# A change to a kernel

A Trainium2 kernel in raw Bass for eight cores. Each change is traced through the code before it is run; then its result is given, and at the end why.

## The inputs

From the reference program:

~~~python
kernel_name = 'mk_sandwich_d1_jaxref_1024_deebfe'
def setup_inputs(seed: int = 0):
    np.random.seed(seed)
    _w = jnp.asarray
    def _L0_attn_setup():
        import jax, jax.numpy as jnp
        import numpy as np
        NUM_HEADS = 16
        HIDDEN = 1024
        HEAD_DIM = HIDDEN // NUM_HEADS
        def _split_heads(x):
            b, s, d = x.shape
            return x.reshape(b, s, NUM_HEADS, HEAD_DIM).transpose(0, 2, 1, 3)
        key = jax.random.key(seed)
        ks = jax.random.split(key, 9)
        B, S, D = (2, 2048, HIDDEN)
        scale = 1.0 / np.sqrt(D)
        inp = {'X': jax.random.normal(ks[0], (B, S, D), dtype=jnp.float32), 'Wq': jax.random.normal(ks[1], (D, D), dtype=jnp.float32) * scale, 'bq': jnp.zeros((D,), dtype=jnp.float32), 'Wk': jax.random.normal(ks[2], (D, D), dtype=jnp.float32) * scale, 'bk': jnp.zeros((D,), dtype=jnp.float32), 'Wv': jax.random.normal(ks[3], (D, D), dtype=jnp.float32) * scale, 'bv': jnp.zeros((D,), dtype=jnp.float32), 'Wo': jax.random.normal(ks[4], (D, D), dtype=jnp.float32) * scale, 'bo': jnp.zeros((D,), dtype=jnp.float32)}
        return inp
    _L0_attn_in = _L0_attn_setup()
    def _L0_ffn_setup():
        import jax, jax.numpy as jnp
        import numpy as np
        DIM = 1024
        HIDDEN = 3072
        SCALE = 1.0 / 127.0
        def _dequant(w_int, dtype):
            return w_int.astype(dtype) * jnp.asarray(SCALE, dtype)
        key = jax.random.key(seed)
        k_x, k_g, k_u, k_d = jax.random.split(key, 4)
        x = jax.random.normal(k_x, (4, 2048, DIM), dtype=jnp.float32)
        w_gate = jax.random.randint(k_g, (HIDDEN, DIM), -127, 128, dtype=jnp.int32)
        w_up = jax.random.randint(k_u, (HIDDEN, DIM), -127, 128, dtype=jnp.int32)
        w_down = jax.random.randint(k_d, (DIM, HIDDEN), -127, 128, dtype=jnp.int32)
        return {'x': x, 'w_gate': w_gate, 'w_up': w_up, 'w_down': w_down}
    _L0_ffn_in = _L0_ffn_setup()
    _d = {
        "L0_attn_X": _L0_attn_in["X"],
        "L0_attn_Wq": _L0_attn_in["Wq"],
        "L0_attn_bq": _L0_attn_in["bq"],
        "L0_attn_Wk": _L0_attn_in["Wk"],
        "L0_attn_bk": _L0_attn_in["bk"],
        "L0_attn_Wv": _L0_attn_in["Wv"],
        "L0_attn_bv": _L0_attn_in["bv"],
        "L0_attn_Wo": _L0_attn_in["Wo"],
        "L0_attn_bo": _L0_attn_in["bo"],
        "L0_ffn_w_gate": _L0_ffn_in["w_gate"],
        "L0_ffn_w_up": _L0_ffn_in["w_up"],
        "L0_ffn_w_down": _L0_ffn_in["w_down"],
    }
    _x0 = _d["L0_attn_X"]
    _d["L0_attn_X"] = jax.random.normal(jax.random.fold_in(jax.random.key(seed), 1), (8, 2048, 1024), dtype=_x0.dtype)
    del _x0
    return _d
~~~

## The kernel

This version passes the check below. Parts that the changes do not touch are left out, as marked.

~~~python
import numpy as np
import ml_dtypes
import concourse.bass as bass
import concourse.mybir as mybir
from concourse.bass_utils import run_bass_kernel_spmd
F32 = mybir.dt.float32
BF16 = mybir.dt.bfloat16
I32 = mybir.dt.int32
AF = mybir.ActivationFunctionType
ALU = mybir.AluOpType
AX = mybir.AxisListType
S = 2048
D = 1024
FF = 3072
NJ = S // 128
NB = S // 512
ND = D // 128
NHC = FF // 128
EPS = 1e-5
EPS_F = EPS * 127.0 ** 4
QSCALE = 0.125
UNITS = []
GROUP_END = {}
GROUP_BEGIN = {}
# ... lines 25 to 34 left out
NU = len(UNITS)
PER_PAIR = NU // ND
def is_diag(u):
    return UNITS[u][2] >= 4 * UNITS[u][1]
def fill_of(c):
    pieces = []
    if c < ND - 1:
# ... lines 42 to 55 left out
        for t, p in sorted(placed, key=lambda x: x[0]):
            if p[0] in ("qk", "v"):
                out.append((t, p))
                if p[-1] == 3:
                    out += [(t, h) for h in held]
                    held = []
            elif out and out[-1][1][0] in ("qk", "v") and out[-1][1][-1] != 3:
                held.append(p)
            else:
                out.append((t, p))
        return out
    for j in range(4):
        for h in range(2):
            for i in range(4):
                pieces.append(("wo", j, h, i))
            if h == 1:
                pieces.append(("lnz", j))
                if j >= 1:
                    pieces.append(("lnx", j - 1))
                if j >= 2:
                    pieces.append(("sq", j - 2))
    return [(0.60 + 0.39 * (i + 1) / len(pieces), p) for i, p in enumerate(pieces)]
PRE_AT = {}
for _i in range(4):
    PRE_AT[3 * PER_PAIR + 10 + 8 * _i] = ("x", _i)
    PRE_AT[7 * PER_PAIR + 4 + 6 * _i] = ("x", 4 + _i)
PRE_AT[5 * PER_PAIR + 20] = ("gu", 2)
PRE_AT[7 * PER_PAIR + 28] = ("gu", 0)
PRE_AT[7 * PER_PAIR + 34] = ("gu", 3)
def opening_walk():
    yield ("t", 0)
# ... lines 87 to 117 left out
def attention_walk():
    due = {}
    for c in range(ND):
# ... lines 121 to 124 left out
        done = 0.0
        for i in range(0, PER_PAIR, 2):
            u = lo + i
            done += cost[i] + cost[i + 1]
            yield ("score", u)
            yield ("score", u + 1)
            if u >= 1 and is_diag(u - 1):
                yield ("mask", u - 1)
            if u >= 4:
                yield ("av", u - 4)
                yield ("av", u - 3)
                if u - 3 in GROUP_END:
                    g = GROUP_END[u - 3]
                    yield ("fin", g)
                    due.setdefault(u + 6, []).append(("recip", g))
                    due.setdefault(u + 14, []).append(("scale", g))
            if is_diag(u):
                yield ("mask", u)
            for ev in due.pop(u, []):
                yield ev
            while todo and todo[0][0] <= done / total + 1e-9:
                yield todo.pop(0)[1]
            if u in PRE_AT:
                yield ("pre", u)
    if is_diag(NU - 1):
        yield ("mask", NU - 1)
    for u in range(NU - 4, NU):
        yield ("av", u)
    yield ("fin", GROUP_END[NU - 1])
    left = [ev for u in sorted(due) for ev in due[u]]
    for ev in left:
        yield ev
GU_ORDER = [(hc, si) for si in range(NB) for hc in (0, 2, 3, 1)]
NPL = len(GU_ORDER)
ST_ORDER = ([(hc, pr) for hc in range(4, NHC - 3) for pr in range(2)]
            + [(hc, pr) for pr in range(2) for hc in range(NHC - 3, NHC)])
NST = len(ST_ORDER)
ST_FIRST = {}
ST_LAST = {}
PAIR_LAST = {}
for _n, (_hc, _pr) in enumerate(ST_ORDER):
    ST_FIRST.setdefault(_hc, _n)
    ST_LAST[_hc] = _n
    PAIR_LAST[_pr] = _n
SUM_AT = {ST_FIRST[_hc - 2] + 1: _hc for _hc in range(6, NHC - 2)}
DIFF_AT = {ST_FIRST[_hc - 1]: _hc for _hc in range(6, NHC - 2)}
SUM_AT.update({ST_FIRST[NHC - 5]: NHC - 2, ST_FIRST[NHC - 4]: NHC - 1})
DIFF_AT.update({ST_FIRST[NHC - 4] + 1: NHC - 2, ST_FIRST[NHC - 3]: NHC - 1})
SUM_COUNT = {_hc: _i + 1 for _i, _hc in enumerate([4, 5] + [SUM_AT[_n] for _n in sorted(SUM_AT)])}
SUM_SLOT = {_hc: 3 if _hc == NHC - 2 else (_hc - 4) % 3 for _hc in range(4, NHC)}
SUM_SLOT[NHC - 1] = SUM_SLOT[NHC - 5]
RAW_SLOT = dict(zip(range(4, NHC), [0, 1, 2, 3, 4, 0, 1, 2, 3, 4, 0, 1, 2, 0, 1, 3, 4, 2, 0, 1]))
RAW_USE = {}
RAW_AT = {}
for _hc in range(4, NHC):
    _prior = [_o for _o in range(4, _hc) if RAW_SLOT[_o] == RAW_SLOT[_hc]]
    RAW_USE[_hc] = len(_prior) + 1
    if _prior:
        RAW_AT[ST_LAST[_prior[-1]] + 1] = _hc
WD_GROUPS = [6, 6, 8, 4]
WD_GROUP = [g for g, size in enumerate(WD_GROUPS) for _ in range(size)]
def post_walk():
    n = 0
    def wo(j):
        for h in range(2):
            for i in range(4):
                yield ("wo", j, h, i)
        yield ("lnz", j)
        yield ("lnx", j - 1)
        yield ("sq", j - 1)
    yield ("sq", 2)
    yield ("yn", 0)
    yield ("yn", 1)
    yield from wo(4)
    yield ("recip", 31)
    yield ("t2", 0)
    yield ("t2", 1)
    yield ("yn", 2)
    yield ("yn", 3)
    for h in range(2):
        for i in range(4):
            yield ("wo", 5, h, i)
    yield ("t2", 2)
    yield ("t2", 3)
    yield ("lnz", 5)
    yield ("lnx", 4)
    yield ("sq", 4)
    yield ("yn", 4)
    for i in range(4):
        yield ("wo", 6, 0, i)
    yield ("gu", 0)
    for i in range(4):
        yield ("wo", 6, 1, i)
    yield ("lnz", 6)
    yield ("lnx", 5)
    yield ("sq", 5)
    yield ("scale", 31)
    n = 1
    for j in range(7, NJ):
        yield ("t2", j - 3)
        yield ("yn", j - 2)
        for h in range(2):
            for i in range(4):
                yield ("wo", j, h, i)
        yield ("lnz", j)
        yield ("lnx", j - 1)
        if j < NJ - 1:
            yield ("sq", j - 1)
        yield ("gu", n)
        n += 1
    yield ("sq", NJ - 2)
    yield ("t2", NJ - 3)
    yield ("yn", NJ - 2)
    yield ("lnx", NJ - 1)
    yield ("cmb", 0, 0)
    yield ("gu", n)
    yield ("sq", NJ - 1)
    yield ("t2", NJ - 2)
    yield ("yn", NJ - 1)
    yield ("cmb", 0, 1)
    yield ("cmb", 0, 2)
    n += 1
    yield ("gu", n)
    yield ("t2", NJ - 1)
    n += 1
    yield ("cmb", 0, 3)
    yield ("cmb", 0, 4)
    for i in range(3):
        yield ("gu", n)
        yield ("cmb", 1, i)
        n += 1
    yield ("gu", n)
    yield ("cmb", 1, 3)
    yield ("cmb", 1, 4)
    for n in range(NST):
        yield ("st", n)
def full_walk():
    for ev in attention_walk():
        if ev not in (("recip", 31), ("scale", 31)):
            yield ev
    yield from post_walk()
def build_program():
    nc = bass.Bass("TRN2", target_bir_lowering=False)
    dX = nc.dram_tensor("x", [S, D], F32, kind="ExternalInput").ap()
    dWqk = nc.dram_tensor("wqk", [ND, 128, 2048], F32, kind="ExternalInput").ap()
    dWv = nc.dram_tensor("wv", [2, 128, 4096], F32, kind="ExternalInput").ap()
    dWo = nc.dram_tensor("wo", [ND, 128, 1024], F32, kind="ExternalInput").ap()
    dBq = nc.dram_tensor("bqr", [128, ND], F32, kind="ExternalInput").ap()
    dBk = nc.dram_tensor("bkr", [128, ND], F32, kind="ExternalInput").ap()
    dBv = nc.dram_tensor("bvr", [128, D], F32, kind="ExternalInput").ap()
    dBo = nc.dram_tensor("bor", [128, D], F32, kind="ExternalInput").ap()
    dWgu = nc.dram_tensor("wgu", [NHC, 128, 2048], I32, kind="ExternalInput").ap()
    dWd = nc.dram_tensor("wd", [NHC, 128, 1024], I32, kind="ExternalInput").ap()
    dCst = nc.dram_tensor("consts", [128, 640], BF16, kind="ExternalInput").ap()
    dY = nc.dram_tensor("y", [S, D], F32, kind="ExternalOutput").ap()
    dDen = nc.dram_tensor("den", [32, 2, 512], F32, kind="Internal").ap()
    dInv = nc.dram_tensor("inv", [32, 2, 512], F32, kind="Internal").ap()
    dX1 = nc.dram_tensor("x1", [S, D], F32, kind="Internal").ap()
    base = (nc.sbuf_base + 63) // 64 * 64
    at = {}
    top = base
    for name, size in (("v", 49152), ("q", 32768), ("k", 8192), ("wqk", 12288), ("xt", 32768),
                       ("wv", 8192), ("xn", 4096), ("p", 8192), ("oab", 12288), ("r", 4096), ("q2", 8192),
                       ("xs", 16384), ("bv", 4096), ("bo", 4096), ("cst", 1280),
                       ("stg", 2048), ("junk", 2048), ("small", 2496)):
        at[name] = top
        top += size
    assert top <= nc.sbuf_usable_end, top
    def sbuf(name, cols, dtype, where, plus=0):
        return nc.alloc_sbuf_tensor_at(name, [128, cols], dtype, offset=at[where] + plus)
    s_v = sbuf("s_v", 24576, BF16, "v")
    s_q = sbuf("s_q", 16384, BF16, "q")
    s_k = sbuf("s_k", 4096, BF16, "k")
    s_wqk = sbuf("s_wqk", 6144, BF16, "wqk")
    s_xt = sbuf("s_xt", 16384, BF16, "xt")
    s_wv = sbuf("s_wv", 4096, BF16, "wv")
    s_p = sbuf("s_p", 6144, BF16, "xn")
    s_oab = sbuf("s_oab", 3072, F32, "oab")
    s_r = sbuf("s_r", 1024, F32, "r")
    s_q2 = sbuf("s_q2", 4096, BF16, "q2")
    s_xs = sbuf("s_xs", 4096, F32, "xs")
    s_xn = sbuf("s_xn", 2048, BF16, "xn")
    s_bv = sbuf("s_bv", 1024, F32, "bv")
    s_bo = sbuf("s_bo", 1024, F32, "bo")
    s_cst = sbuf("s_cst", 640, BF16, "cst")
    s_stg = sbuf("s_stg", 1024, BF16, "stg")
    s_junk = sbuf("s_junk", 1024, BF16, "junk")
    s_small = sbuf("s_small", 624, F32, "small")
    s_x0 = sbuf("s_x0", 6144, F32, "p")
    s_h = sbuf("s_h", 49152, BF16, "v")
    s_gp = [sbuf("s_gp0", 2048, BF16, "k"), sbuf("s_gp1", 2048, BF16, "k", 4096),
            sbuf("s_gp2", 2048, BF16, "bv"), sbuf("s_gp3", 2048, BF16, "wqk", 4096)]
    s_wr = [sbuf("s_wr0", 2048, BF16, "xs"), sbuf("s_wr1", 2048, BF16, "xs", 4096),
            sbuf("s_wr2", 2048, BF16, "wqk", 8192), sbuf("s_wr3", 2048, BF16, "k"),
            sbuf("s_wr4", 2048, BF16, "k", 4096)]
    s_wn = [sbuf("s_wn0", 1536, BF16, "q2"), sbuf("s_wn1", 1536, BF16, "q2", 3072),
            sbuf("s_wn2", 1536, BF16, "bo"), sbuf("s_wn3", 1536, BF16, "xs", 8192)]
    s_m3 = [sbuf("s_m30", 512, F32, "xn"), sbuf("s_m31", 512, F32, "bv", 2048)]
    s_m4 = [sbuf("s_m40", 512, F32, "xn", 2048), sbuf("s_m41", 512, F32, "junk")]
    s_m1 = [sbuf("s_m10", 512, F32, "bv"), sbuf("s_m11", 512, F32, "q2", 6144)]
    s_g11 = [sbuf("s_g110", 512, BF16, "xn"), sbuf("s_g111", 512, BF16, "bv", 2048)]
    s_xc = sbuf("s_xc", 12288, BF16, "p")
    s_xy = sbuf("s_xy", 4096, F32, "xt", 16384)
    s_xa = sbuf("s_xa", 4096, F32, "xt", 16384)
    s_xb = sbuf("s_xb", 8192, F32, "v", 16384)
    s_z = sbuf("s_z", 2048, F32, "q2")
    s_wdt = [sbuf("s_wd%d" % i, 1024, BF16, w, off) for i, (w, off) in enumerate(
        [("xs", 12288 + 2048 * k) for k in range(2)] + [("wv", 2048 * k) for k in range(4)]
        + [("xt", 2048 * k) for k in range(8)]
        + [("p", 2048 * k) for k in range(8)] + [("xs", 8192 + 2048 * k) for k in range(2)])]
    IDT = s_cst[:, 0:128]
    MASK2 = s_cst[:, 128:384]
    ONES = s_cst[:, 384:512]
    NEG8 = s_cst[:, 512:640]
    bq = s_small[:, 0:8]
    bk = s_small[:, 8:16]
    nB = s_small[:, 16:24]
    mx1 = s_small[:, 24:40]
    ca = s_small[:, 40:56]
    mhalf = s_small[:, 56:57]
    bst = s_small[:, 64:64 + 48]
    agg = s_small[:, 112:112 + 8]
# ... lines 347 to 353 left out
    ps = nc.alloc_psum_tensor("ps", [128, 4096], F32)
    def bank(i):
        return ps[:, 512 * i:512 * (i + 1)]
    def two(i):
        return ps[:, 512 * i:512 * (i + 2)]
# ... lines 359 to 374 left out
    m_gs = [sem("gu_raw_in%d" % i) for i in range(5)]
    m_wd = [sem("wd_in%d" % i) for i in range(len(WD_GROUPS))]
    m_den = [sem("den_stored%d" % i) for i in range(3)]
    m_dt = [sem("den_spread%d" % i) for i in range(2)]
# ... lines 379 to 411 left out
    m_ze = sem("z_out")
    m_x1 = sem("x1_out")
    m_nm = sem("x1_mean")
    m_sqs = sem("x1_sq")
# ... lines 416 to 424 left out
    m_ws = sem("w_sum")
# ... lines 426 to 436 left out
    def xt(si, kc, lo, n):
        o = 4096 * si + 512 * kc + lo
        return s_xt[:, o:o + n]
    def xt_tile(j):
        return s_xt[:, 4096 * (j // 4):4096 * (j // 4 + 1)].rearrange(
            "p (c n) -> p c n", c=ND)[:, :, 128 * (j % 4):128 * (j % 4 + 1)]
    def q_at(c):
        return s_q[:, S * c:S * (c + 1)]
    def k_at(c):
        return s_k[:, S * (c % 2):S * (c % 2 + 1)]
    def v_at(j, c):
        return s_v[:, 192 * (ND * j + c):192 * (ND * j + c + 1)]
    def wqk_at(c, w):
        o = 2048 * (c % 3) + (0 if w == "q" else 1024)
        return s_wqk[:, o:o + 1024]
    def wo_at(c):
        if c < 4:
            return s_wv[:, 1024 * c:1024 * (c + 1)]
        if c < 6:
            return s_wqk[:, 4096 + 1024 * (c - 4):4096 + 1024 * (c - 3)]
        return s_wqk[:, 1024 * (c - 6):1024 * (c - 5)]
    def p_at(u):
        return s_p[:, 1024 * (u % 6):1024 * (u % 6 + 1)]
    def oab(g, i):
        o = 1024 * (g % 3) + 512 * i
        return s_oab[:, o:o + 512]
    def r_at(g):
        return s_r[:, 512 * (g % 2):512 * (g % 2 + 1)]
    def x_at(j):
        return s_xy[:, 1024 * (j % 4):1024 * (j % 4 + 1)]
    def x_blk(pr, name):
        si = 2 * pr
        if name in ("b11", "s7"):
            o = 4096 * si + (2048 if name == "s7" else 0)
        elif name in ("s6", "b22"):
            o = 4096 * (si + 1) + (2048 if name == "b22" else 0)
        else:
            o = 6144 * pr + 2048 * ("s1", "s3", "s4").index(name)
            return s_xc[:, o:o + 2048]
        return s_xt[:, o:o + 2048]
    def gp_at(hc, which, kc):
        o = (0, 1024)[kc // 4] if which == "gate" else (1536, 512)[kc // 4]
        return s_gp[hc][:, o + 128 * (kc % 4):o + 128 * (kc % 4 + 1)]
    def w_blk(hc, name):
        if name in ("w5", "w2", "w1"):
            o = 512 * ("w5", "w2", "w1").index(name)
            return s_wn[SUM_SLOT[hc]][:, o:o + 512]
        o = 512 * ("a11", "a22", "w7", "w6").index(name)
        return s_wr[RAW_SLOT[hc]][:, o:o + 512]
    def x0_at(j):
        k = j % 10
        return s_x0[:, 1024 * k:1024 * (k + 1)] if k < 6 else s_xs[:, 1024 * (k - 6):1024 * (k - 5)]
    def x2_at(j):
        if j < 4:
            return s_xs[:, 1024 * j:1024 * (j + 1)]
        if j < 8:
            return s_xa[:, 1024 * (j - 4):1024 * (j - 3)]
        return s_xb[:, 1024 * (j - 8):1024 * (j - 7)]
    def xn_at(j):
        return s_xn[:, 1024 * (j % 2):1024 * (j % 2 + 1)]
    def z_at(j):
        return s_z[:, 1024 * (j % 2):1024 * (j % 2 + 1)]
    def h_at(hc, lo, n):
        return s_h[:, S * hc + lo:S * hc + lo + n]
    def bst_at(j, h):
        return bst[:, 12 * (j % 4) + 6 * h:12 * (j % 4) + 6 * h + 6]
    def mean_at(j):
        return agg[:, 2 * (j % 4):2 * (j % 4) + 1]
    def var_at(j):
        return agg[:, 2 * (j % 4) + 1:2 * (j % 4) + 2]
    def lncell(j, i):
        return lnc[:, 16 * (j % 4) + i:16 * (j % 4) + i + 1]
    VE0 = NJ
    def pe_prog(pe):
        bank_free = {}
        n = {"qk": 0, "v": 0, "nrm": 0, "f": 0, "wo": 0, "t": 0}
        def claim(b):
            if b in bank_free:
                pe.wait_ge(*bank_free.pop(b))
        def fbank():
            return 6 + n["f"] % 2
        def v_piece(half, j, i, b):
            if i == 0:
                claim(b)
                pe.wait_ge(m_wv, 16 * (half + 1))
            for kc in (2 * i, 2 * i + 1):
                m = pe.matmul(bank(b), xt(j // 4, kc, 128 * (j % 4), 128),
                              s_wv[:, 512 * kc:512 * (kc + 1)], start=(kc == 0), stop=(kc == ND - 1))
            if i == 3:
                m.then_inc(m_vp, 1)
                n["v"] += 1
                bank_free[b] = (m_ve, n["v"])
        def qk_piece(w, c, si, i, b):
            if i == 0:
                claim(b)
                pe.wait_ge(m_wqk[c % 3], 16 * (c // 3 + 1))
            for kc in (2 * i, 2 * i + 1):
                m = pe.matmul(bank(b), wqk_at(c, w)[:, 128 * kc:128 * (kc + 1)], xt(si, kc, 0, 512),
                              start=(kc == 0), stop=(kc == ND - 1))
            if i == 3:
                m.then_inc(m_qp, 1)
                n["qk"] += 1
                bank_free[b] = (m_q0, n["qk"]) if c == 0 else (m_qe, n["qk"] - 8)
        def norms(w, c, b):
            i = 2 * c + (w == "k")
            claim(b)
            pe.wait_ge(m_sq, 7 + i if c == 0 else 4 * (i + 1))
            for si in range(NB):
                m = pe.matmul(bank(b)[32 * si:32 * (si + 1), :], ONES[:, 0:32],
                              s_q2[:, 2048 * (i % 2) + 512 * si:2048 * (i % 2) + 512 * (si + 1)],
                              start=True, stop=True, tile_position=(0, 32 * si),
                              skip_group_check=True)
            m.then_inc(m_np, 1)
            bank_free[b] = (m_nx, i + 1)
        def bound_row(c, b):
            claim(b)
            pe.wait_ge(m_nx, 2 * c + 2)
            for i in range(2):
                m = pe.matmul(bank(b)[0:1, 128 * i:128 * (i + 1)],
                              qkmb[:, 4 * (c % 2) + 2 * i:4 * (c % 2) + 2 * i + 1], IDT,
                              start=True, stop=True, skip_group_check=True)
            m.then_inc(m_tp, 1)
            bank_free[b] = (m_tx, c + 1)
        def bound_bias(c, b):
            claim(b)
            pe.wait_ge(m_be, c + 1)
            pe.matmul(bank(b)[:, 0:1], NEG8[0:1, :], rowb[:, c:c + 1], start=True, stop=True,
                      skip_group_check=True).then_inc(m_bp, 1)
            bank_free[b] = (m_nb, c + 1)
        def transposes(src, b, done):
            dst = bank(b).bitcast(BF16)
            for c in range(ND):
                m = pe.transpose(dst[:, 128 * c:128 * (c + 1)], src[:, 128 * c:128 * (c + 1)], IDT)
            m.then_inc(done, 1)
        def tail_t(j):
            b = 4 + j % 2
            claim(b)
            pe.wait_ge(m_yn, j + 1)
            transposes(xn_at(j), b, m_yt)
            bank_free[b] = (m_yc, j + 1)
# ... lines 577 to 600 left out
        for ev in full_walk():
# ... lines 602 to 620 left out
            elif ev[0] == "av":
# ... lines 622 to 630 left out
                for i in range(2):
                    if u in GROUP_BEGIN and g > 0:
                        pe.wait_ge((m_oa, m_ob)[i], g)
                    elif u in GROUP_BEGIN:
# ... lines 635 to 655 left out
            elif ev[0] == "wo":
                j, h, i = ev[1:]
                if j == 4 and h == 0 and i == 0:
                    for b in range(4):
                        bank_free[b] = (m_ex, NU)
# ... lines 661 to 663 left out
                if i == 0:
                    claim(b)
                    if h == 0 and j % 4 == 0:
                        pe.wait_ge(m_on, 2 * (28 + j // 4 + 1))
                    if j == 0 and h == 0:
                        for k in range(3):
                            pe.wait_ge(m_wo[k], 16)
                for c in (2 * i, 2 * i + 1):
                    m = pe.matmul(bank(b), q_at(c)[:, 128 * j:128 * (j + 1)],
                                  wo_at(c)[:, 512 * h:512 * (h + 1)],
                                  start=(c == 0), stop=(c == ND - 1))
                if i == 3:
                    m.then_inc(m_op, 1)
                    bank_free[b] = (m_ze, 2 * j + h + 1)
            elif ev[0] == "t2":
                if ev[1] < NJ - 1:
                    tail_t(ev[1])
            elif ev[0] == "gu":
                k = ev[1]
                hc, si = GU_ORDER[k]
                bg = 6 if k < 12 else 2 * (k % 4)
                pe.wait_ge(m_gu[hc], 16)
                if hc == 0:
                    pe.wait_ge(m_yc, 4 * si + 4)
                claim(bg)
                for kc in range(ND):
                    m = pe.matmul(bank(bg), gp_at(hc, "gate", kc),
                                  xt(si, kc, 0, 512), start=(kc == 0), stop=(kc == ND - 1))
                m.then_inc(m_gp, 1)
                bank_free[bg] = (m_si, k + 1)
                if k == 11:
                    tail_t(NJ - 1)
                claim(bg + 1)
                for kc in range(ND):
                    m = pe.matmul(bank(bg + 1), gp_at(hc, "up", kc),
                                  xt(si, kc, 0, 512), start=(kc == 0), stop=(kc == ND - 1))
                m.then_inc(m_up, 1)
                bank_free[bg + 1] = (m_h, k + 1)
            elif ev[0] == "st":
                n_ = ev[1]
                hc, pr = ST_ORDER[n_]
                b0 = 4 * (n_ % 2)
                if n_ == ST_FIRST[hc]:
                    pe.wait_ge(m_ws, 2 * SUM_COUNT[hc])
                    pe.wait_ge(m_wf, hc - 3)
                if n_ < 2:
                    pe.wait_ge(m_xk, 5 * (n_ + 1))
                    for b in range(b0, b0 + 4):
                        claim(b)
                else:
                    pe.wait_ge(m_hs, 2 * (n_ - 1))
                def product(w, x, b, first, last):
                    for i in range(4):
                        m = pe.matmul(bank(b0 + b), w_blk(hc, w)[:, 128 * i:128 * (i + 1)],
                                      x_blk(pr, x)[:, 512 * i:512 * (i + 1)],
                                      start=(first and i == 0), stop=(last and i == 3),
                                      skip_group_check=True)
                    m.then_inc(m_sp, 1)
                product("a11", "s3", 0, True, False)
                product("a22", "s4", 1, True, False)
                product("w1", "s1", 2, True, False)
                product("w6", "s6", 3, True, True)
                pe.wait_ge(m_mc, 3 * n_ + 1)
                product("w5", "b22", 0, False, True)
                pe.wait_ge(m_mc, 3 * n_ + 2)
                product("w2", "b11", 1, False, True)
                pe.wait_ge(m_mc, 3 * n_ + 3)
                product("w7", "s7", 2, False, True)
        def down(hc, j, h):
            m = pe.matmul(bank(2 * (j % 4) + h), h_at(hc, 128 * j, 128),
                          s_wdt[hc][:, 512 * h:512 * (h + 1)],
                          start=(hc == 0), stop=(hc == NHC - 1), skip_group_check=True)
            if hc == NHC - 1:
                m.then_inc(m_dp, 1)
        pe.wait_ge(m_wd[0], 16 * WD_GROUPS[0])
        pe.wait_ge(m_hs, 2 * (NST - 1))
        for hc in range(6):
            for j in range(2):
                for h in range(2):
                    down(hc, j, h)
        pe.wait_ge(m_hs, 2 * NST)
        for hc in range(6):
            for h in range(2):
                down(hc, 2, h)
        pe.wait_ge(m_wd[1], 16 * WD_GROUPS[1])
        for hc in range(6, 12):
            for j in range(3):
                for h in range(2):
                    down(hc, j, h)
        pe.wait_ge(m_wd[2], 16 * WD_GROUPS[2])
        for j in range(3):
            for hc in range(12, NHC):
                if j == 0 and hc == 20:
                    pe.wait_ge(m_wd[3], 16 * WD_GROUPS[3])
                for h in range(2):
                    down(hc, j, h)
        for j in range(3, NJ):
            if j >= 4:
                pe.wait_ge(m_y, j - 3)
            for h in range(2):
                for hc in range(NHC):
                    down(hc, j, h)
    def act_prog(act):
        act.dma_start(s_cst[:], dCst).then_inc(m_cst, 16)
        act.dma_start(bq, dBq).then_inc(m_bias, 16)
        act.dma_start(bk, dBk).then_inc(m_bias, 16)
        def qk0_out(w, si, k):
            act.wait_ge(m_qp, k + 1)
            if k == 0:
                act.wait_ge(m_bias, 32)
            dst = (q_at if w == "q" else k_at)(0)[:, 512 * si:512 * (si + 1)]
            act.activation(dst, bank(6 + k % 2), AF.Identity,
                           bias=(bq if w == "q" else bk)[:, 0:1], scale=1.0).then_inc(m_q0, 1)
        def xn_out(t):
            act.wait_ge(m_rs, t + 1)
            if t >= 2:
                act.wait_ge(m_xt, t - 1)
            act.activation(xn_at(t), x0_at(t), AF.Identity, bias=lncell(t, 2),
                           scale=lncell(t, 1)).then_inc(m_xn, 1)
        xn_out(0)
        xn_out(1)
        q0 = 0
        for ev in opening_walk():
            if ev[0] == "t":
                j = ev[1]
                act.wait_ge(m_xt, j + 1)
                act.copy(xt_tile(j), bank(4 + j % 2).bitcast(BF16)[:, 0:1024].rearrange(
                    "p (c n) -> p c n", c=ND)).then_inc(m_xc, 1)
                if j + 2 < NJ:
                    xn_out(j + 2)
            elif ev[0] == "qk":
                qk0_out(ev[1], ev[2], q0)
                q0 += 1
        def bound(c):
            act.wait_ge(m_tx, c + 1)
            act.activation(Bw[:, 16 + c:17 + c], Bw[:, 2 * c:2 * c + 1], AF.Ln, bias=0.0,
                           scale=Bw[:, 2 * c + 1:2 * c + 2]).then_inc(m_bl, 1)
            act.wait_ge(m_bl, c + 1)
            act.activation(rowb[:, c:c + 1], Bw[:, 16 + c:17 + c], AF.Exp, bias=0.0,
                           scale=0.5).then_inc(m_be, 1)
        bound(0)
        def silu11(n_):
            act.wait_ge(m_cb, 4 * n_ + 4)
            act.activation(s_g11[n_ % 2][:], s_m4[n_ % 2][:], AF.Silu, bias=0.0,
                           scale=1.0 / 127.0).then_inc(m_s11, 1)
        for ev in full_walk():
            if ev[0] == "score":
                u = ev[1]
                c, b, kt, off, w = UNITS[u]
                act.wait_ge(m_sc, u + 1)
                if u >= 6:
                    act.wait_ge(m_av, u - 5)
                if u == 0:
                    act.wait_ge(m_xt, NJ)
                if u % PER_PAIR == 0:
                    act.wait_ge(m_nb, c + 1)
                src = two(2 * (u % 2)).rearrange("p (i n) -> p i n", i=2)[:, :, 0:w]
                dst = p_at(u).rearrange("p (i n) -> p i n", i=2)[:, :, 0:w]
                act.activation(dst, src, AF.Exp, bias=nB[:, c:c + 1], scale=QSCALE).then_inc(m_ex, 1)
            elif ev[0] == "fin":
                g = ev[1]
                act.wait_ge(m_av, G_LAST[g] + 1)
                if g >= 3:
                    act.wait_ge(m_den[g % 3], 32 * (g // 3))
                    act.wait_ge(m_on, 2 * (g - 2))
                act.copy(oab(g, 1), bank(5)).then_inc(m_ob, 1)
            elif ev[0] == "bnd":
                bound(ev[1])
            elif ev[0] == "sq":
                j = ev[1]
                act.wait_ge(m_x1, j + 1)
                act.wait_ge(m_nm, j + 1)
                if j >= 1:
                    act.wait_ge(m_sqs, j)
                act.activation(s_junk[:], x2_at(j), AF.Square, bias=lncell(j, 8), scale=1.0,
                               accum_out=lncell(j, 11)).then_inc(m_sqs, 1)
            elif ev[0] == "yn":
                j = ev[1]
                if j == 0:
                    act.wait_ge(m_av, NU)
                act.wait_ge(m_rb, j + 1)
                if j >= 2:
                    act.wait_ge(m_yt, j - 1)
                act.activation(xn_at(j), x2_at(j), AF.Identity, bias=lncell(j, 10),
                               scale=lncell(j, 9)).then_inc(m_yn, 1)
            elif ev[0] == "t2":
# ... lines 850 to 854 left out
                act.copy(xt_tile(j), bank(4 + j % 2).bitcast(BF16)[:, 0:1024].rearrange(
                    "p (c n) -> p c n", c=ND)).then_inc(m_yc, 1)
            elif ev[0] == "gu":
                k = ev[1]
                bg = 6 if k < 12 else 2 * (k % 4)
# ... lines 860 to 886 left out
    def dve_prog(v):
        n = {"bs": 0, "var": 0, "qk": 0, "v": 0, "gr": 0}
        def stats(src, j, ready=None):
            for h in range(2):
                if ready is not None:
                    v.wait_ge(*ready[h])
                v.bn_stats(bst_at(j, h), src[:, 512 * h:512 * (h + 1)]).then_inc(m_bs, 1)
                n["bs"] += 1
            v.wait_ge(m_bs, n["bs"])
            v.bn_aggr(agg[:, 2 * (j % 4):2 * (j % 4) + 2],
                      bst[:, 12 * (j % 4):12 * (j % 4) + 12]).then_inc(m_var, 1)
            n["var"] += 1
        def v_out(half, j, b):
            n["v"] += 1
            v.wait_ge(m_vp, n["v"])
            dst = s_v[:, 192 * (ND * j + 4 * half):192 * (ND * j + 4 * half + 4)].rearrange(
                "p (c n) -> p c n", n=192)
            src = bank(b).rearrange("p (c i n) -> p c i n", c=4, i=2)
            bias = s_bv[:, 512 * half:512 * (half + 1)].rearrange("p (c i n) -> p c i n", c=4, i=2)
            v.tensor_tensor(dst[:, :, 0:64], src[:, :, 0, :], bias[:, :, 0, :], ALU.add)
            v.tensor_tensor(dst[:, :, 128:192], src[:, :, 1, :], bias[:, :, 1, :],
                            ALU.add).then_inc(m_ve, 1)
        def norm_max(w, c):
            i = 2 * c + (w == "k")
            v.wait_ge(m_np, i + 1)
            col = 4 * (c % 2) + 2 * (w == "k")
            v.reduce_max(qkmb[:, col:col + 1], bank(fb()), axis=AX.X).then_inc(m_nx, 1)
        def bound_max(c):
            v.wait_ge(m_tp, c + 1)
            v.reduce_max(Bw[:, 2 * c:2 * c + 2],
                         bank(fb())[0:1, 0:256].rearrange("p (i n) -> p i n", i=2),
                         axis=AX.X).then_inc(m_tx, 1)
        def bound_out(c):
            v.wait_ge(m_bp, c + 1)
            v.tensor_copy(nB[:, c:c + 1], bank(fb())[:, 0:1]).then_inc(m_nb, 1)
        fills = [8]
        def fb():
            return 6 + fills[0] % 2
        def w_sums(hc):
            wr, wn = s_wr[RAW_SLOT[hc]], s_wn[SUM_SLOT[hc]]
            v.wait_ge(m_gs[RAW_SLOT[hc]], 16 * RAW_USE[hc])
            prior = [o for o in range(4, hc) if SUM_SLOT[o] == SUM_SLOT[hc]]
            if prior:
                v.wait_ge(m_sp, 7 * (ST_LAST[prior[-1]] + 1))
            v.tensor_tensor(wn[:, 0:1024], wr[:, 0:1024], wr[:, 1024:2048], ALU.add).then_inc(m_ws, 1)
            v.tensor_tensor(wn[:, 1024:1536], wr[:, 0:512], wr[:, 512:1024], ALU.add).then_inc(m_ws, 1)
        def w_differences(hc):
            wr = s_wr[RAW_SLOT[hc]]
            v.wait_ge(m_ws, 2 * SUM_COUNT[hc])
            v.tensor_tensor(wr[:, 1024:1536], wr[:, 1024:1536], wr[:, 512:1024], ALU.subtract)
            v.tensor_tensor(wr[:, 1536:2048], wr[:, 1536:2048], wr[:, 0:512], ALU.subtract).then_inc(m_wf, 1)
# ... lines 938 to 955 left out
        v_out(0, 14, 2)
        bound_out(0)
        fills[0] += 1
        v_out(0, 15, 3)
        zdone = 0
        for ev in full_walk():
            if ev[0] == "mask":
                u = ev[1]
                v.wait_ge(m_ex, u + 1)
                blk = p_at(u).rearrange("p (i n) -> p i n", i=2)[:, :, 0:128]
                v.tensor_tensor(blk, blk, MASK2.rearrange("p (i n) -> p i n", i=2),
                                ALU.mult).then_inc(m_mk, 1)
            elif ev[0] == "qk":
                w, c, si, i = ev[1:]
                if i == 3:
                    n["qk"] += 1
                    v.wait_ge(m_qp, 8 + n["qk"])
                    if w == "k" and si == 0 and c >= 2:
                        v.wait_ge(m_sc, PER_PAIR * (c - 1))
                    dst = (q_at if w == "q" else k_at)(c)[:, 512 * si:512 * (si + 1)]
                    v.tensor_scalar(dst, bank(fb()), (bq if w == "q" else bk)[:, c:c + 1], None,
                                    ALU.add).then_inc(m_qe, 1)
                    fills[0] += 1
            elif ev[0] == "v":
                half, j, i = ev[1:]
                if i == 3:
                    v_out(half, j, fb())
                    fills[0] += 1
            elif ev[0] == "nrm":
                norm_max(ev[1], ev[2])
                fills[0] += 1
            elif ev[0] == "bnd":
                bound_max(ev[1])
                fills[0] += 1
            elif ev[0] == "bias":
                bound_out(ev[1])
                fills[0] += 1
            elif ev[0] == "fin":
                g = ev[1]
                v.wait_ge(m_av, G_LAST[g] + 1)
                if g >= 3:
                    v.wait_ge(m_den[g % 3], 32 * (g // 3))
                    v.wait_ge(m_on, 2 * (g - 2))
                v.tensor_copy(oab(g, 0), bank(4)).then_inc(m_oa, 1)
            elif ev[0] == "recip":
                g = ev[1]
                v.wait_ge(m_dt[g % 2], 16 * (g // 2 + 1))
                if g >= 2:
                    v.wait_ge(m_is[g % 2], 16 * (g // 2))
                v.reciprocal(tinv[:, 8 * (g % 2):8 * (g % 2) + 8],
                             tden[:, 8 * (g % 2):8 * (g % 2) + 8]).then_inc(m_rc, 1)
            elif ev[0] == "scale":
                g = ev[1]
                c, b = g // 4, g % 4
                v.wait_ge(m_ib[g % 2], 32 * (g // 2 + 1))
                v.wait_ge(m_ob, g + 1)
                for i in range(2):
                    r = slice(64 * i, 64 * i + 64)
                    v.tensor_tensor(q_at(c)[r, 512 * b:512 * (b + 1)], oab(g, i)[r, :],
                                    r_at(g)[r, :], ALU.mult).then_inc(m_on, 1)
            elif ev[0] == "wo":
                j, h, i = ev[1:]
                if i == 3:
                    bk_ = (6 if j < 4 else 2 * (j % 2)) + h
                    v.wait_ge(m_op, 2 * j + h + 1)
                    if j >= 2 and h == 0:
                        v.wait_ge(m_x1, j - 1)
                    if j == 0 and h == 0:
                        v.wait_ge(m_bo, 16)
                    v.tensor_tensor(z_at(j)[:, 512 * h:512 * (h + 1)], bank(bk_),
                                    s_bo[:, 512 * h:512 * (h + 1)], ALU.add).then_inc(m_ze, 1)
            elif ev[0] == "lnz":
                j = ev[1]
                if j >= 4:
                    v.wait_ge(m_rb, j - 3)
                stats(z_at(j), j, [(m_ze, 2 * j + 1), (m_ze, 2 * j + 2)])
            elif ev[0] == "lnx":
                j = ev[1]
                v.wait_ge(m_rs, NJ + j + 1)
                v.wait_ge(m_x2[j], 16)
                v.scalar_tensor_tensor(x2_at(j), z_at(j), lncell(j, 1), x2_at(j), ALU.mult,
                                       ALU.add).then_inc(m_x1, 1)
            elif ev[0] == "gu":
                k = ev[1]
                hc, si = GU_ORDER[k]
                bg = 6 if k < 12 else 2 * (k % 4)
                v.wait_ge(m_si, k + 1)
                v.wait_ge(m_up, k + 1)
                v.tensor_tensor(h_at(hc, 512 * si, 512), s_stg[:, 512 * (k % 2):512 * (k % 2 + 1)],
                                bank(bg + 1), ALU.mult).then_inc(m_h, 1)
                if k == 12:
                    w_sums(4)
                    w_differences(4)
                if k == 14:
                    w_sums(5)
                    w_differences(5)
            elif ev[0] == "cmb":
                pr, i = ev[1:]
                si = 2 * pr
                b11, b21 = xt(si, 0, 0, 2048), xt(si, 4, 0, 2048)
                b12, b22 = xt(si + 1, 0, 0, 2048), xt(si + 1, 4, 0, 2048)
                if i == 0:
                    v.wait_ge(m_yc, 8 * (pr + 1))
                if i == 3:
                    v.wait_ge(m_up, 8 * (pr + 1))
                    v.wait_ge(m_xk, 5 * pr + 3)
                out, a, b_, op = ((x_blk(pr, "s1"), b11, b22, ALU.add),
                                  (x_blk(pr, "s3"), b12, b22, ALU.subtract),
                                  (x_blk(pr, "s4"), b21, b11, ALU.subtract),
                                  (x_blk(pr, "s6"), b12, b11, ALU.add),
                                  (x_blk(pr, "s7"), b21, b22, ALU.add))[i]
                v.tensor_tensor(out, a, b_, op).then_inc(m_xk, 1)
            elif ev[0] == "st":
                n_ = ev[1]
                hc, pr = ST_ORDER[n_]
                b0, e, lo = 4 * (n_ % 2), n_ % 2, 1024 * pr
                if n_ == 0:
                    v.wait_ge(m_yn, NJ)
                    for i in range(NJ):
                        v.wait_ge(m_xs[i], 16)
                v.wait_ge(m_sp, 7 * n_ + 5)
                v.wait_ge(m_ps, 2 * n_ + 1)
                v.tensor_tensor(s_m4[e][:], s_m3[e][:], bank(b0), ALU.subtract).then_inc(m_cb, 1)
                v.wait_ge(m_sp, 7 * n_ + 6)
                v.wait_ge(m_ps, 2 * n_ + 2)
                v.tensor_tensor(s_m1[e][:], s_m1[e][:], bank(b0 + 1), ALU.subtract).then_inc(m_cb, 1)
                v.wait_ge(m_cb, 4 * n_ + 2)
                v.tensor_tensor(s_m1[e][:], s_m1[e][:], bank(b0 + 3), ALU.add).then_inc(m_cb, 1)
                v.wait_ge(m_sp, 7 * n_ + 7)
                v.tensor_tensor(s_m4[e][:], s_m4[e][:], bank(b0 + 2), ALU.add).then_inc(m_cb, 1)
                v.wait_ge(m_s12, n_ + 1)
                v.wait_ge(m_cb, 4 * n_ + 3)
                v.tensor_tensor(h_at(hc, lo + 512, 512), s_stg[:, 512 * e:512 * (e + 1)], s_m1[e][:],
                                ALU.mult).then_inc(m_hs, 1)
                if n_ in SUM_AT:
                    w_sums(SUM_AT[n_])
                if n_ in DIFF_AT:
                    w_differences(DIFF_AT[n_])
                v.wait_ge(m_s11, n_ + 1)
                v.tensor_tensor(h_at(hc, lo, 512), s_g11[e][:], bank(b0 + 1), ALU.mult).then_inc(m_hs, 1)
        for j in range(NJ):
            if j >= 4:
                v.wait_ge(m_tb, j - 3)
            stats(two(2 * (j % 4)), j, [(m_dp, 2 * j + 1), (m_dp, 2 * j + 2)])
            v.wait_ge(m_tb, j + 1)
            v.scalar_tensor_tensor(x_at(j), two(2 * (j % 4)), lncell(j, 1), x_at(j), ALU.mult,
                                   ALU.add).then_inc(m_y, 1)
    def pool_prog(g):
        n = {"st": 0, "qk": 0, "wd": 0}
        def step(i):
            n["st"] += 1
            i.then_inc(m_pst, 1)
            g.wait_ge(m_pst, n["st"])
        def rsigma(j, out, var, mean, eps, shift, done, extra=None):
            step(g.tensor_scalar(lncell(j, 0), var, eps, None, ALU.add))
            step(g.tensor_tensor(out, lncell(j, 0), mhalf, ALU.pow))
            i = g.tensor_scalar(shift, mean, out, -1.0, ALU.mult, ALU.mult)
            if extra is not None:
                step(i)
                i = g.tensor_tensor(shift, shift, extra, ALU.add)
            i.then_inc(done, 1)
        def square(w, c, si, first):
            i = 2 * c + (w == "k")
            n["qk"] += 1
            if c == 0:
                g.wait_ge(m_q0, n["qk"])
            else:
                g.wait_ge(m_qe, n["qk"] - 8)
            if i >= 2 and first:
                g.wait_ge(m_np, i - 1)
            src = (q_at if w == "q" else k_at)(c)[:, 512 * si:512 * (si + 1)]
            g.tensor_mul(s_q2[:, 2048 * (i % 2) + 512 * si:2048 * (i % 2) + 512 * (si + 1)],
                         src, src).then_inc(m_sq, 1)
        def wqk_load(c):
            if c >= 3:
                g.wait_ge(m_qp, 8 * (c - 2))
            g.dma_start(s_wqk[:, 2048 * (c % 3):2048 * (c % 3 + 1)], dWqk[c]).then_inc(m_wqk[c % 3], 16)
        def x_again(j):
            g.dma_start(x2_at(j), dX[128 * j:128 * (j + 1), :]).then_inc(m_x2[j], 16)
        def gu_load(hc):
            g.dma_start(s_gp[hc][:], dWgu[hc]).then_inc(m_gu[hc], 16)
        def raw_load(hc):
            k = RAW_SLOT[hc]
            g.dma_start(s_wr[k][:], dWgu[hc]).then_inc(m_gs[k], 16)
        def wd_load():
            g.dma_start(s_wdt[n["wd"]][:], dWd[n["wd"]]).then_inc(m_wd[WD_GROUP[n["wd"]]], 16)
            n["wd"] += 1
        def v_ones(j):
            g.memset(s_v[:, 1536 * j:1536 * (j + 1)].rearrange("p (a n) -> p a n", n=192)[:, :, 64:128],
                     1.0).then_inc(m_vo, 1)
        g.dma_start(s_wv[:], dWv[0]).then_inc(m_wv, 16)
        for j in range(8):
            v_ones(j)
        g.wait_ge(m_ones, 1)
        for j in range(NJ):
            g.wait_ge(m_var, j + 1)
            if j >= 4:
                g.wait_ge(m_xn, j - 3)
            step(g.tensor_copy(mx1[:, j:j + 1], mean_at(j)))
            rsigma(j, lncell(j, 1), var_at(j), mean_at(j), EPS, lncell(j, 2), m_rs)
            if j == 2:
                wqk_load(0)
            if 3 <= j < 11:
                v_ones(j + 5)
            if j == 12:
                wqk_load(1)
            if j in (9, 13):
                square("q", 0, j // 4 - 2, j == 9)
            if j in (10, 14):
                square("k", 0, j // 4 - 2, False)
        square("q", 0, 2, False)
        square("k", 0, 2, False)
        square("q", 0, 3, False)
        square("k", 0, 3, False)
        wqk_load(2)
        g.wait_ge(m_vp, NJ)
        g.dma_start(s_wv[:], dWv[1]).then_inc(m_wv, 16)
        wqk_load(3)
        for ev in full_walk():
            if ev[0] == "qk":
                w, c, si, i = ev[1:]
                if i == 3:
                    square(w, c, si, si == 0)
            elif ev[0] == "bias":
                c = ev[1]
                if c + 3 < ND:
                    wqk_load(c + 3)
                if c == 4:
                    g.wait_ge(m_vp, 2 * NJ)
                    g.dma_start(s_wv[:].rearrange("p (k n) -> p k n", k=4),
                                dWo[0:4].rearrange("k p n -> p k n")).then_inc(m_wo[0], 16)
# ... lines 1187 to 1192 left out
            elif ev[0] == "lnz":
# ... lines 1194 to 1199 left out
                g.tensor_tensor(lncell(j, 8), ca[:, j:j + 1], mx1[:, j:j + 1],
                                ALU.subtract).then_inc(m_nm, 1)
            elif ev[0] == "sq":
                j = ev[1]
                g.wait_ge(m_sqs, j + 1)
# ... lines 1205 to 1207 left out
            elif ev[0] == "pre":
# ... lines 1209 to 1215 left out
                else:
                    if i == 2:
                        g.wait_ge(m_ve, 2 * NJ)
                    gu_load(i)
            elif ev[0] == "lnx" and 4 <= ev[1] < NJ - 6:
                x_again(ev[1] + 6)
            elif ev == ("recip", 31):
# ... lines 1223 to 1225 left out
            elif ev == ("scale", 31):
                g.wait_ge(m_on, 64)
                gu_load(1)
            elif ev[0] == "gu":
                k = ev[1]
                if k == 3:
# ... lines 1232 to 1250 left out
            elif ev[0] == "st":
# ... lines 1252 to 1265 left out
                if n_ == PAIR_LAST[0] + 1:
                    g.wait_ge(m_sp, 7 * (PAIR_LAST[0] + 1))
                    for _ in range(WD_GROUPS[1]):
                        wd_load()
                if n_ == PAIR_LAST[0] + 2:
                    for _ in range(WD_GROUPS[2]):
                        wd_load()
        g.wait_ge(m_sp, 7 * NST)
        for _ in range(WD_GROUPS[3]):
            wd_load()
        for j in range(NJ):
# ... lines 1277 to 1281 left out
    def sp_prog(sp):
# ... lines 1283 to 1289 left out
        def x1_store(j):
            sp.wait_ge(m_x1, j + 1)
            sp.dma_start(dX1[128 * j:128 * (j + 1), :], x2_at(j)).then_inc(m_xs[j], 16)
        def spread(g):
            sp.wait_ge(m_oa, g + 1)
            sp.dma_start(dDen[g, 0:1, :], oab(g, 0)[64:65, :]).then_inc(m_den[g % 3], 16)
            sp.wait_ge(m_ob, g + 1)
            sp.dma_start(dDen[g, 1:2, :], oab(g, 1)[0:1, :]).then_inc(m_den[g % 3], 16)
            sp.wait_ge(m_den[g % 3], 32 * (g // 3 + 1))
            if g >= 2:
                sp.wait_ge(m_rc, g - 1)
            sp.dma_start(tden[:, 8 * (g % 2):8 * (g % 2) + 8],
                         dDen[g].rearrange("i (p f) -> (i p) f", f=8)).then_inc(m_dt[g % 2], 16)
        def gather(g):
            sp.wait_ge(m_rc, g + 1)
            sp.dma_start(dInv[g].rearrange("i (p f) -> (i p) f", f=8),
                         tinv[:, 8 * (g % 2):8 * (g % 2) + 8]).then_inc(m_is[g % 2], 16)
            sp.wait_ge(m_is[g % 2], 16 * (g // 2 + 1))
            if g >= 2:
                sp.wait_ge(m_on, 2 * (g - 1))
            for i in range(2):
                sp.dma_start(r_at(g)[64 * i:64 * i + 64, :],
                             dInv[g, i:i + 1, :].partition_broadcast(64)).then_inc(m_ib[g % 2], 16)
        for ev in full_walk():
            if ev[0] == "fin":
                spread(ev[1])
            elif ev[0] == "recip":
                gather(ev[1])
            elif ev[0] == "lnx" and ev[1] >= 4:
                x1_store(ev[1])
                if ev[1] < 8:
                    x1_store(ev[1] - 4)
        def x1_again(j):
            sp.wait_ge(m_xs[j], 16)
            if j >= 4:
                sp.wait_ge(m_yo[j % 4], 16 * (j // 4))
            sp.dma_start(x_at(j), dX1[128 * j:128 * (j + 1), :]).then_inc(m_xr[j % 4], 16)
        sp.wait_ge(m_wd[2], 16 * WD_GROUPS[2])
        sp.wait_ge(m_sp, 7 * NST)
        for j in range(4):
            x1_again(j)
        for j in range(NJ):
            sp.wait_ge(m_y, j + 1)
            sp.dma_start(dY[128 * j:128 * (j + 1), :], x_at(j)).then_inc(m_yo[j % 4], 16)
            if j >= 1 and j + 3 < NJ:
                x1_again(j + 3)
        for i in range(4):
            sp.wait_ge(m_yo[i], 64)
    DIAG_NO = {}
# ... lines 1339 to 1341 left out
    G_LAST = {g: u for u, g in GROUP_END.items()}
# ... lines 1343 to 1349 left out
def kernel(L0_attn_X, L0_attn_Wq, L0_attn_bq, L0_attn_Wk, L0_attn_bk,
# ... lines 1351 to 1353 left out
    X = np.ascontiguousarray(np.asarray(L0_attn_X, dtype=f32))
    def by_pair(w):
        return np.asarray(w, f32).reshape(ND, 128, ND, 128).transpose(2, 1, 0, 3).reshape(ND, 128, 1024)
# ... lines 1357 to 1364 left out
    def by_hidden(w):
        return np.asarray(w, np.int32).reshape(NHC, 128, ND, 128).transpose(0, 3, 2, 1).reshape(NHC, 128, 1024)
    wg, wu = by_hidden(L0_ffn_w_gate), by_hidden(L0_ffn_w_up)
    wgu = np.ascontiguousarray(np.concatenate([wg[:, :, :512], wu[:, :, 512:], wg[:, :, 512:], wu[:, :, :512]],
                                              axis=2))
    wd = np.ascontiguousarray(np.asarray(L0_ffn_w_down, np.int32).T.reshape(NHC, 128, D))
    consts = np.zeros((128, 640), dtype=ml_dtypes.bfloat16)
    consts[:, 0:128] = np.eye(128, dtype=f32)
# ... lines 1373 to 1385 left out
~~~

## The check

Each version is built for the chip and then run in the instruction-level simulator with its race detector on. The run must end, and the outputs must be finite and agree with the reference within bounds. A version can fail by a data race, a semaphore race, a deadlock, NaN or inf, wrong values, a read of memory that it has not written, or a refusal by the build. The simulator fills memory that was never written with NaN and refuses most reads of bytes that still belong to an earlier tile.

## Change 1, to the kernel above

~~~diff
--- before.py
+++ after.py
@@ -212,12 +212,12 @@
     yield ("yn", 4)
     for i in range(4):
         yield ("wo", 6, 0, i)
+    yield ("lnx", 5)
+    yield ("sq", 5)
     yield ("gu", 0)
     for i in range(4):
         yield ("wo", 6, 1, i)
     yield ("lnz", 6)
-    yield ("lnx", 5)
-    yield ("sq", 5)
     yield ("scale", 31)
     n = 1
     for j in range(7, NJ):
@@ -230,30 +230,28 @@
         yield ("lnx", j - 1)
         if j < NJ - 1:
             yield ("sq", j - 1)
-        yield ("gu", n)
-        n += 1
+        if j != NJ - 2:
+            yield ("gu", n)
+            n += 1
+        if j in (11, 12, 13):
+            yield ("cmb", 0, j - 11)
     yield ("sq", NJ - 2)
+    yield ("lnx", NJ - 1)
+    yield ("gu", n)
+    yield ("yn", NJ - 2)
+    yield ("sq", NJ - 1)
     yield ("t2", NJ - 3)
-    yield ("yn", NJ - 2)
-    yield ("lnx", NJ - 1)
-    yield ("cmb", 0, 0)
-    yield ("gu", n)
-    yield ("sq", NJ - 1)
+    yield ("gu", n + 1)
+    yield ("yn", NJ - 1)
     yield ("t2", NJ - 2)
-    yield ("yn", NJ - 1)
-    yield ("cmb", 0, 1)
-    yield ("cmb", 0, 2)
-    n += 1
-    yield ("gu", n)
+    yield ("gu", n + 2)
     yield ("t2", NJ - 1)
-    n += 1
     yield ("cmb", 0, 3)
     yield ("cmb", 0, 4)
     for i in range(3):
-        yield ("gu", n)
+        yield ("gu", n + 3 + i)
         yield ("cmb", 1, i)
-        n += 1
-    yield ("gu", n)
+    yield ("gu", n + 6)
     yield ("cmb", 1, 3)
     yield ("cmb", 1, 4)
     for n in range(NST):
@@ -751,10 +749,13 @@
                 for h in range(2):
                     down(hc, j, h)
         pe.wait_ge(m_wd[2], 16 * WD_GROUPS[2])
+        for hc in range(12, 20):
+            for j in range(3):
+                for h in range(2):
+                    down(hc, j, h)
+        pe.wait_ge(m_wd[3], 16 * WD_GROUPS[3])
         for j in range(3):
-            for hc in range(12, NHC):
-                if j == 0 and hc == 20:
-                    pe.wait_ge(m_wd[3], 16 * WD_GROUPS[3])
+            for hc in range(20, NHC):
                 for h in range(2):
                     down(hc, j, h)
         for j in range(3, NJ):
@@ -1043,7 +1044,8 @@
                 v.wait_ge(m_up, k + 1)
                 v.tensor_tensor(h_at(hc, 512 * si, 512), s_stg[:, 512 * (k % 2):512 * (k % 2 + 1)],
                                 bank(bg + 1), ALU.mult).then_inc(m_h, 1)
-                if k == 12:
+                if k == 10:
+                    v.wait_ge(m_x1, NJ)
                     w_sums(4)
                     w_differences(4)
                 if k == 14:
@@ -1087,12 +1089,15 @@
                 v.wait_ge(m_cb, 4 * n_ + 3)
                 v.tensor_tensor(h_at(hc, lo + 512, 512), s_stg[:, 512 * e:512 * (e + 1)], s_m1[e][:],
                                 ALU.mult).then_inc(m_hs, 1)
-                if n_ in SUM_AT:
+                late = n_ in SUM_AT and n_ in DIFF_AT
+                if n_ in SUM_AT and not late:
                     w_sums(SUM_AT[n_])
                 if n_ in DIFF_AT:
                     w_differences(DIFF_AT[n_])
                 v.wait_ge(m_s11, n_ + 1)
                 v.tensor_tensor(h_at(hc, lo, 512), s_g11[e][:], bank(b0 + 1), ALU.mult).then_inc(m_hs, 1)
+                if late:
+                    w_sums(SUM_AT[n_])
         for j in range(NJ):
             if j >= 4:
                 v.wait_ge(m_tb, j - 3)
~~~

### Trace

1. The hunks in diff order.
   - post_walk, front: `("lnx", 5)` and `("sq", 5)` move ahead of `("gu", 0)`, `wo(6,1,*)` and `("lnz", 6)`. They touch z slots, `lncell`, m_x1, m_sqs and m_rb.
   - post_walk, loop and tail: `gu` is skipped at j = 14, `cmb(0,0..2)` comes after `gu` at j = 11, 12, 13, and the last `gu`, `yn`, `sq`, `t2` are reordered. They touch banks 4 to 7, `s_xc`, `s_xt`, `s_xn`, m_yc, m_yn, m_yt and m_xk.
   - PE down: hc 12..19 now loops hc outside j, then one wait on m_wd[3], then hc 20..23.
   - DVE `gu`: `w_sums(4)` and `w_differences(4)` move from k = 12 to k = 10, with a new `v.wait_ge(m_x1, NJ)`. They touch `s_wn0` and `s_wr0`.
   - DVE `st`: where n_ is in both SUM_AT and DIFF_AT, `w_sums` comes last.

2. Are all `gu` numbers emitted once, in order? gu 0 comes first. The loop j = 7..13 gives 1..7, j = 14 none, j = 15 gives 8, so n = 9. Then come 9, 10, 11, then 12, 13, 14, then n+6 = 15. That is sixteen in order, so the thresholds k+1 on m_gp, m_up, m_si and m_h still match.

3. Moved lnx 5. On DVE it waits `m_rs >= NJ + 6`, which Pool reaches at lnz 5, earlier in the walk, and `m_x2[5]`, a load by a `pre` event of attention. It reads z slot 1. wo(6,0) wrote slot 0 after `m_x1 >= 5`. wo(7,0), the next writer of slot 1, waits m_x1 >= 6. The order lnx 4, 5, 6 is kept.

4. Moved sq 5. ACT waits m_x1 >= 6, m_nm >= 6 (Pool lnz 5) and m_sqs >= 5. Pool now meets sq 5 before lnz 6, waiting m_sqs >= 6. That chain is ACT sq 5, DVE lnx 5, Pool lnz 5, all earlier, so there is no cycle. Of Pool's counts, lnz 6 on DVE needs m_rb >= 3 only. Tiles 5 and 6 use `lncell` slots 1 and 2. Pool's lnx 5 also calls `x_again(11)`, into `s_xb`. lnx 4 sends x_again(10) into that buffer earlier, and the AV reads of `s_v` precede yn 0 through `m_av >= NU`. The rest of Pool's sq branch is left out.

5. Does each `gu` with hc 0 find its transposes? It waits `m_yc >= 4*si + 4`: k = 4 at j = 10 needs 8, and t2 7 is in that trip. k = 8 at j = 15 needs 12, and t2 11 ran at j = 14. k = 12 needs 16, and t2 15 precedes it on ACT. PE emits tail_t(15) inside gu 11, before PE's gu 12.

6. Can the tail deadlock? ACT order: gu 8, sq 14, gu 9, yn 14, sq 15, t2 13, gu 10, yn 15, t2 14, gu 11, t2 15.
   PE order: gu 8, gu 9, tail 13, gu 10, tail 14, gu 11 gate, tail 15, gu 11 up.
   - yn 14 needs m_yt >= 13 (tail 12, at j = 15) and m_rb >= 15 (Pool sq 14).
   - tail 13 needs m_yn >= 14, from yn 13 at j = 15, and bank 5 free by m_yc 12.
   - yn 15 needs m_yt >= 14, which is tail 13, and m_rb >= 16, which is Pool sq 15 after ACT sq 15.
   - tail 14 needs m_yn >= 15, and bank 4 by m_yc 13.
   - tail 15 needs m_yn >= 16 and m_yc >= 14. Both come on ACT ahead of its gu 11.
   - ACT sq 15 needs m_x1 >= 16. DVE lnx 15 stands before DVE gu 9 and needs m_rs >= 32, from Pool lnz 15.

   Each producer stands earlier in its own queue. gu 9 claims banks 6 and 7 by m_si 9 and m_h 9, from k = 8.

7. Is a bank shared? wo uses 0 to 3 here, tails 4 and 5, gu through k = 11 uses 6 and 7. gu 12 takes 0 and 1 under the m_ze claims of wo 14, gu 14 takes 4 and 5 under m_yc 15 and 16. The Trainium skill's PSUM page asks for ordering by bank and quadrant, and each claim gives it.

8. cmb(0,0) at j = 11 waits `m_yc >= 8`. t2 0..8 are earlier on ACT, so it is met. It reads `s_xt` si 0 and 1, written by those copies. Outputs s1, s3, s4 lie in bytes 0..12287 of "p": `s_p` and oab slot 0. Is `s_p` still being read by PE? m_yc >= 8 follows the yn chain, and yn 0 waited `m_av >= NU`. Oab slot 0 was last group 30, whose scale reads precede m_on, waited by the last `wo` block; SP waited m_den for its stores. The p-region `s_wdt` loads are later, in `st` and after it.
   The in-place cmb 3 and 4 stay after gu 11, with m_up >= 8 and m_xk >= 3, so PE's reads of si 0 and 1 are finished. m_xk keeps its counting order.

9. w_sums(4) at k = 10 writes `s_wn0`, q2 bytes 0..3071, on top of z slot 0. Last z readers are lnx 14 and lnx 15, both on DVE before gu 9. DVE program order does not make completion visible, as the Trainium skill's VectorE page warns for dependent pairs; `m_x1 >= 16` does, since both increments are attached to them. lnz 14 and 15 reads are covered by the m_bs waits. The wait cannot hang, as lnx 15 is ahead.

10. Is raw weight 4 present by then? `w_sums` waits `m_gs[0] >= 16`. raw_load(4) is in Pool's left-out `gu` branch, so its place cannot be read. Its slot `s_wr0` overlies x2 tile 0, stored at lnx 4. Until the load lands DVE waits; it cannot read stale bytes. A hang would need Pool to issue it late and behind DVE's k >= 11 work. Of DVE's counts, PE's gu 11 needs only m_h 11, already signalled before this wait, so even a load gated on gu 11's m_up could proceed. Residual doubt, no fault shown.

11. `late`: odd 1..31 hold sums of hc 6..21, and 30 and 32 hold 22 and 23. Differences are at even 2..32, then 33 and 34. So late is n_ = 30 and 32. At 30, differences(20) waits SUM_COUNT[20], reached at n_ = 29; at 32, differences(21) waits the sum made at 31. Sum order 20, 22, 21, 23 is unchanged, so m_ws counts hold. Sum 22 uses slot 3 with no prior; sum 23 waits m_sp >= 224, from st 31. Differences 22 at 33 and 23 at 34 come after, as do PE's readers st 35 and 36.

12. Down: banks 0..5 hold j = 0..2. Each hc 0..23 is added once, start only at hc 0, stop at 23. m_wd[2] guards hc 12..19 and m_wd[3] guards 20..23. m_dp still rises in order j, h, because hc 23 of j 0 precedes j 1's.

13. No fault was found. The riskiest new access is the early write of `s_wn0` over z, closed by `v.wait_ge(m_x1, NJ)`; next is cmb's early write into `s_xc`, closed by the m_yc wait. The left-out Pool `gu` branch is the remaining doubt. The forecast is a pass.

Verdict before the run: it passes the check (chance of passing: 85 in 100).

### Result

The version passed the check. It also gave the right result on a Trainium2 chip.

## Why change 1 passed

A near version failed with a data race:

~~~text
RaceCondition: Single-core race (core 0)
WRITE(s_wn0_72) without proper synchronization with prior op READ(s_z_88) which is DVE instruction #563, but this WRITE is only synchronized with DVE instructions through #561.
[cut]
~~~

From that version to this one:

~~~diff
--- before.py
+++ after.py
@@ -1045,5 +1045,6 @@
                 v.tensor_tensor(h_at(hc, 512 * si, 512), s_stg[:, 512 * (k % 2):512 * (k % 2 + 1)],
                                 bank(bg + 1), ALU.mult).then_inc(m_h, 1)
-                if k == 8:
+                if k == 10:
+                    v.wait_ge(m_x1, NJ)
                     w_sums(4)
                     w_differences(4)
~~~

The riskiest new access is `w_sums(4)`. It writes `s_wn0`, bytes 0 to 3071 of "q2", over z slot 0 (bytes 0 to 4095), last read by lnx 14. `v.wait_ge(m_x1, NJ)` keeps it right: m_x1 is incremented by each lnx, so 16 means that lnx 14 has completed. At k == 10, gu 10's own wait for m_si 11 appears to give the same order, because sq 15, with its wait for m_x1 16, stands ahead of gu 10 on ACT (the body of ACT's gu branch is left out). The run does not separate the new wait from the move.

The near version called it at k == 8 with no such wait. There lnx 14 stands just ahead of gu 8, and the message's READ(s_z), DVE #563, is lnx 14, unordered with the WRITE(s_wn0): the bn_stats reads of z are covered by the m_bs waits, and the earlier lnx reads by the wait for m_x1 14 at wo 15. gu 8's waits do not help: through PE, `m_yc` >= 12 reaches back to tile 11, and ahead of its gu 8 ACT has waited for no more than m_x1 14 (sq 13). A wait for 16 also forces the call past gu 8: lnx 15 stands after it on DVE, so that wait at k == 8 would never end, while a wait for 15 there would already cover lnx 14 (neither was run).

At the old place, k == 12, `m_up` protected it: PE's gu 12 waits `m_yc` >= 16, which follows yn 15, sq 15 and m_x1 16.

The deciding rule comes from the message: the detector does not take DVE queue order as ordering a write after a read. The Trainium skill measures the missing order for same-engine read-after-write only, so harm on the chip from the near version is unclear (not run).

The trace in hindsight. The forecast was right. Step 9 decided it: the overlap of `s_wn0` with z slot 0, closed by `m_x1 >= 16`, with lnx 15 ahead of the wait. The near version's message confirms that this order had to be made by a wait. Step 10 rested on the left-out Pool `gu` branch, and step 4 on the left-out part of Pool's sq branch. The pass settles both doubts for the simulator: the raw load for hc 4 arrives without a hang and the earlier lnx 5 and sq 5 race with nothing. The chip run gave the right result as well.

To carry over. When a Vector write into a reused buffer is moved earlier in a raw Bass kernel, find which wait used to imply that the last reader of those bytes had completed, and check that a wait at the new place still does. Check too, where it waits for that queue's own increments, that these come from instructions ahead of it on that queue.
